# A change to a kernel

A Trainium2 kernel in raw Bass. Each change is traced through the code before it is run; then its result is given, and at the end why.

## The inputs

The reference program's inputs, by name, type and shape:

~~~text
x: float32 [1250, 1024]
src: int32 [20000]
dst: int32 [20000]
L0_gnn_W: float32 [1024, 1024]
L0_gnn_b: float32 [1024]
L0_mix_Wq: float32 [1024, 1024]
L0_mix_bq: float32 [1024]
L0_mix_Wk: float32 [1024, 1024]
L0_mix_bk: float32 [1024]
L0_mix_Wv: float32 [1024, 1024]
L0_mix_bv: float32 [1024]
L0_mix_Wo: float32 [1024, 1024]
L0_mix_bo: float32 [1024]
L0_mix_P: float32 [16, 64, 64]
L0_ffn_Wg: float32 [8, 1024, 128]
L0_ffn_Wu: float32 [8, 1024, 128]
L0_ffn_Wd: float32 [8, 128, 1024]
L0_ffn_Wr: float32 [1024, 8]
L0_ffn_temperature: float32 [1]
~~~

## The kernel

This version passes the check below. Parts that the changes do not touch are left out, as marked.

~~~python
from contextlib import ExitStack
import concourse.bass as bass
import numpy as np
from concourse import mybir
F32 = mybir.dt.float32
F32R = mybir.dt.float32r
F16 = mybir.dt.float16
I32 = mybir.dt.int32
ALU = mybir.AluOpType
ACT = mybir.ActivationFunctionType
AX_X = mybir.AxisListType.X
RMAX = bass.bass_isa.ReduceOp.max
# ... lines 13 to 15 left out
NT = (N + P - 1) // P
NP = NT * P
KC = D // P
W = D // 2
# ... lines 20 to 22 left out
NCH = (E_EDGES + 4 * P - 1) // (4 * P) * 4
# ... lines 24 to 40 left out
CHUNKS = ((0, 512), (512, 1024), (1024, 1250))
QW = (512, 512, 256)
# ... lines 43 to 58 left out
def _job_ids():
# ... lines 60 to 75 left out
    return {n: k for k, n in enumerate(names)}
JOB = _job_ids()
JOBS_DVE = {n: k for k, n in enumerate(n for n in JOB if n[0] != "q")}
# ... lines 79 to 89 left out
def gps_layer(nc, x, src, dst, wk_nat, wq_nat, pbd, bk_col, bq_col, wv_pan, bv, wh_pan, bh, wo_t, bo,
              wgu_pan, wd_pan, wr_t, temp, out):
    ctx = ExitStack()
    with ctx:
        def at(name, shape, dt, off):
            return nc.alloc_sbuf_tensor_at(name, shape, dt, offset=off)
        def sem(name):
            return ctx.enter_context(nc.semaphore(name))
# ... lines 98 to 163 left out
        mixR = [[at(f"mix{p}{j}R", [P, W], F32, off) for j, off in enumerate(mix_off[p])] for p in range(2)]
        mixL = [[at(f"mix{p}{j}L", [P, W], F32R, off) for j, off in enumerate(mix_off[p])] for p in range(2)]
# ... lines 166 to 174 left out
        cR = [at(f"cR{k}", [P, NT, P], F32, off) for k, off in enumerate(coff)]
        cL = [at(f"cL{k}", [P, NT, P], F32R, off) for k, off in enumerate(coff)]
        cH = [at(f"cH{k}", [P, NT, P], F32R, off + 5120) for k, off in enumerate(coff)]
# ... lines 178 to 193 left out
        wdH = [at(f"wd{q}H", [P, 4, W], F32R, off) for q, off in enumerate(
            (OW0, OW0 + 16384, OH, OH + 16384, OX + 20480, OW1, OW1 + 16384))]
        wdL = [at(f"wd{q}L", [P, 4, W], F32R, off) for q, off in enumerate(
            (OW0 + 8192, OW0 + 24576, OH + 8192, OH + 24576, OX + 28672, OW1 + 8192, OW1 + 24576))]
        hx_off = ((OS, OS + 8192, OS + 4096), (OS + 2048, OS + 6144, OX + 36864))
        hxH = [[at(f"hx{s}{k}H", [P, 4, P], F32R, off) for k, off in enumerate(hx_off[s])] for s in range(2)]
        hxL = [[at(f"hx{s}{k}L", [P, 4, P], F32R, off + 2048) for k, off in enumerate(hx_off[s])] for s in range(2)]
# ... lines 201 to 226 left out
        O_LOADS = ((0, 1, 0), (1, 2, 1), (2, 3, 2), (3, 4, 3), (4, 5, 12), (5, 10, 4), (10, 13, 9), (13, 14, 1),
                   (14, 15, 2), (15, 16, 3), (16, 17, 0), (17, 20, 4))
        O_LANDING = (0, 1, 2, 3, 5, 4, 5, 1, 2, 3, 0, 4)
        def ob(d):
            first, last, room = next(load for load in O_LOADS if load[0] <= d < load[1])
            room += d - first
            return ob_few[:, room, :] if room < 4 else ob_many[:, room - 4, :] if room < 12 else ob_fifth[:]
        def ob_in(d):
            n = next(n for n, load in enumerate(O_LOADS) if load[0] <= d < load[1])
# ... lines 236 to 251 left out
        MIX_MADE = ((1, 3), (3, 5), (0, 2), (2, 4))
        def down_out(d):
            return (0, d) if d < NT else (1, (d - HALF) % NT)
        ps = nc.alloc_psum_tensor("ps", [P, 8 * BANK], F32)
        def bank(b, n=BANK):
            return ps[:, b * BANK:b * BANK + n]
        def job_bank(name):
            return bank(2 + JOB[name] % 3)
# ... lines 260 to 266 left out
        in_w = [[sem(f"in_w{k}_{piece}") for piece in range(4)] for k in range(2)]
# ... lines 268 to 288 left out
        in_gu = [[sem(f"in_gu{k}_{g}") for g in range(2)] for k in range(2)]
        in_d = [sem(f"in_d{k}") for k in range(2)]
        wd_st = [sem(f"wd_st_{part}") for part in ("hi", "lo")]
# ... lines 292 to 296 left out
        ln_step = sem("ln_step")
        ln_sqrt = sem("ln_sqrt")
        xn_done = sem("xn_done")
        xn_right = sem("xn_right")
        t1_done = sem("t1_done")
        xh_done = sem("xh_done")
        xl_done = sem("xl_done")
        pan_hi = sem("pan_hi")
        pan_lo = sem("pan_lo")
        mm_done = sem("mm_done")
        ev = sem("ev")
        eq = sem("eq")
        fold_hi = sem("fold_hi")
        bias_mm = sem("bias_mm")
        bias_ev = sem("bias_ev")
        edge_step = sem("edge_step")
        range_mm = sem("range_mm")
        hot_ready = sem("hot_ready")
        hot_used = sem("hot_used")
        rest_ready = [sem(f"rest_ready{p}") for p in range(2)]
        rest_used = [sem(f"rest_used{p}") for p in range(2)]
        win_out = sem("win_out")
        acc_step = sem("acc_step")
        k_ready = sem("k_ready")
        kv_done = sem("kv_done")
        kvf = sem("kvf")
        kv_hi = sem("kv_hi")
        kv_lo = sem("kv_lo")
        deg_mm = sem("deg_mm")
# ... lines 326 to 332 stand in the diff
        h_hi = sem("h_hi")
        h_lo = sem("h_lo")
        c_own = sem("c_own")
        c_hi = sem("c_hi")
        c_lo = sem("c_lo")
        x_in = [sem(f"x_in{hf}") for hf in range(2)]
        a_done = sem("a_done")
        a_dr = sem("a_dr")
        x1s = sem("x1s")
        x2n = sem("x2n")
        t2_done = sem("t2_done")
        x2h = sem("x2h")
        x2l = sem("x2l")
        z_mm = sem("z_mm")
        z_out = sem("z_out")
        zs_mm = sem("zs_mm")
        rt = sem("rt")
        rt_act = sem("rt_act")
        wT_mm = sem("wT_mm")
        wT_out = sem("wT_out")
        gu_hi = sem("gu_hi")
        gu_lo = sem("gu_lo")
        gate_mm = sem("gate_mm")
        up_mm = sem("up_mm")
        silu_done = sem("silu_done")
        prod_step = sem("prod_step")
        wd_mix = sem("wd_mix")
        wd_hi = sem("wd_hi")
        wd_lo = sem("wd_lo")
# ... lines 362 to 379 left out
        def drained(name):
            if name[0] == "q":
                return eq, name[1] + 1
            return ev, JOBS_DVE[name] + 1
        def made(name):
            return mm_done, JOB[name] + 1
# ... lines 386 to 391 left out
        block = ctx.enter_context(nc.Block())
        @block.sync
        def _(sp):
# ... lines 395 to 400 left out
            def load_fold(f, kc):
                n = fold_index(f, kc)
                if n >= 2:
                    sp.wait_ge(*made(("fold", (n - 2) // KC, (n - 2) % KC)))
# ... lines 405 to 442 left out
            sp.wait_ge(*made(("v", 0, NT - 1)))
            load_panel(0, wv_pan[1])
            sp.wait_ge(*drained(("v", 0, NT - 1)))
# ... lines 446 to 451 left out
            sp.wait_ge(*drained(("k", 0, NT - 1)))
# ... lines 453 to 467 left out
            def load_wo(g):
                if g >= 2:
                    sp.wait_ge(*made(("m", g - 2, 1)))
# ... lines 471 to 473 left out
            def store_m(g, h):
                k = 2 * g + h
                sp.wait_ge(*drained(("m", g, h)))
                sp.dma_start(m_d[h, 0, :, M_ROWS[g], :], mH[:, k % 2, :].bitcast(F32)).then_inc(m_st[k % 2], 16)
                sp.dma_start(m_d[h, 1, :, M_ROWS[g], :], mL[:, k % 2, :].bitcast(F32)).then_inc(m_st[k % 2], 16)
            def store_mixed(n):
                k, (j, q) = n // 4, MIX_MADE[n % 4]
                sp.wait_ge(wd_hi, n + 1)
                sp.dma_start(mt_d[q - 2, 0, :, k, :], mixH[:].bitcast(F32)).then_inc(wd_st[0], 16)
                sp.wait_ge(wd_lo, n + 1)
                if n:
                    sp.wait_ge(wd_st[1], 16 * n)
                sp.dma_start(mt_d[q - 2, 1, :, k, :], mixL[k % 2][j][:].bitcast(F32)).then_inc(wd_st[1], 16)
            def store_q(j):
                m, c = j // 3, j % 3
                first, last = CHUNKS[c][0], CHUNKS[c][0] + QW[c]
                sp.wait_ge(eq, j + 1)
                if c == 2:
                    sp.wait_ge(pads, 2)
                sp.dma_start(qT_d[m, :, first:last], qF[c][:, 0:QW[c]]).then_inc(q_st[c], 16)
            for g in range(2):
                load_wo(g)
            sp.wait_ge(deg_mm, 1)
            sp.wait_ge(*drained(("k", 1, NT - 1)))
            sp.dma_start(bhb[:], bh.to_broadcast([P, D])).then_inc(in_bh, 16)
            for j in range(24):
                if 1 <= j <= KC - 2:
                    load_fold(3, j + 1)
                if j == 2:
                    sp.wait_ge(dg, 1)
                    sp.dma_start(deg_d.rearrange("(g c) -> g c", g=4), drow[:]).then_inc(deg_way, 16)
                if j == 3:
                    sp.wait_ge(deg_way, 16)
                    with nc.allow_non_contiguous_dma(reason="1280 degrees"):
                        sp.dma_start(dtmp[:, 0, :], deg_d.rearrange("(t q) -> q t", q=P)).then_inc(deg_way, 16)
                if j == 12:
                    sp.wait_ge(*made(("q", 11)))
# ... lines 511 to 519 stand in the diff
                    store_mixed(j - KC - 4)
            store_q(23)
            sp.wait_ge(*made(("q", 23)))
            load_panel(1, wh_pan[1])
            for n in range(12, 16):
                store_mixed(n)
            for p in range(2):
                sp.wait_ge(m_st[p], 32 * KC)
            def load_own(t):
                sp.dma_start(own[:, t % 4, :], c_d[t, :, t * P:(t + 1) * P]).then_inc(in_own[t % 4], 16)
            def load_mix_panel(q):
                blocks = slice(0 if q == 0 else 4, 4 if q == 0 else 8)
                for part in range(2):
                    source = mt_d[q - 2, part] if 2 <= q < 6 else m_d[q // 6, part, :, blocks, :]
                    sp.dma_start((mwH, mwL)[part][q % 2][:].bitcast(F32), source).then_inc(in_w[0][2 * (q % 2) + part], 16)
            def load_q(t):
                sp.wait_ge(*made(("h", 1, t)))
                cols = slice(t * P, (t + 1) * P)
                for k in range(2):
                    sp.dma_start(qR[k][:, :, cols], qT_d[4 * k:4 * k + 4, :, cols].rearrange("k q n -> q k n"))\
                      .then_inc(in_q[t // HALF], 16)
            for w in range(NWIN - 3, NWIN):
                sp.wait_ge(c_st[w % 3], 16 * (w // 3 + 1))
            for t in range(4):
                load_own(t)
            for n in range(NT):
                sp.wait_ge(c_own, n + 1)
                sp.dma_start(c_d[n, :, n * P:(n + 1) * P], own[:, n % 4, :]).then_inc(own_st, 16)
                if n + 4 < NT:
# ... lines 549 to 552 left out
            sp.wait_ge(*made(("h", 0, NT - 1)))
# ... lines 554 to 568 left out
            sp.wait_ge(*drained(("h", 1, NT - 1)))
            sp.wait_ge(h_lo, 2 * NT)
            sp.wait_ge(wd_st[0], 256)
            sp.wait_ge(wd_st[1], 256)
# ... lines 573 to 603 left out
            for i in range(2 * NT):
# ... lines 605 to 614 left out
                elif 13 <= i < 2 * NT - 2:
# ... lines 616 to 621 left out
            def load_wb(n):
# ... lines 623 to 625 left out
                first, last = CHUNKS[c]
                sp.dma_start(wB[n % 2][:, 0:last - first], wx_d[e:e + 1, first:last].to_broadcast([P, last - first]))\
# ... lines 628 to 631 left out
            def store_down(k, part):
                sp.wait_ge((wd_hi, wd_lo)[part], 16 + k + 1)
                sp.dma_start(wd_d[MADE[k] - 2, part], (wdH, wdL)[part][1][:].bitcast(F32)).then_inc(wd_st[part], 16)
# ... lines 635 to 637 left out
            def make_panels(n):
# ... lines 639 to 646 left out
                if n == 8:
                    store_down(1, 1)
                    sp.wait_ge(wd_st[0], 256 + 32)
# ... lines 650 to 658 left out
                if n == 14:
# ... lines 660 to 662 left out
                    sp.wait_ge(wd_st[1], 256 + 80)
# ... lines 664 to 670 left out
            def load_o(n):
                (first, last, room), (hf, t) = O_LOADS[n], down_out(O_LOADS[n][0])
                target = ob(first).unsqueeze(1) if last - first == 1 else ob_many[:, room - 4:room - 4 + last - first, :]
                source = x1_d[t:t + last - first, :, hf * W:(hf + 1) * W].rearrange("t q n -> q t n")
# ... lines 675 to 681 left out
            sp.wait_ge(wd_st[0], 256 + 80)
# ... lines 683 to 707 left out
        @block.gpsimd
        def _(pool):
# ... lines 710 to 714 left out
            def panel_lo(k, pieces=range(4)):
                for piece in pieces:
# ... lines 717 to 719 left out
                    pool.tensor_tensor(wL[k][:, kcs, :], wR[k][:, kcs, :], wH[k][:, kcs, :].bitcast(F32),
                                       ALU.subtract).then_inc(pan_lo, 1)
# ... lines 722 to 725 left out
            pool.wait_ge(consts, 7)
            pool.affine_select(out=qmask[:], in_=qmask[:], compare_op=ALU.is_ge, fill=0.0, base=0,
                               pattern=[[-WIN, 4]], channel_multiplier=1).then_inc(consts, 1)
            pool.wait_ge(consts, 8)
            pool.affine_select(out=qmask[:], in_=qmask[:], compare_op=ALU.is_ge, fill=0.0, base=WIN - 1,
                               pattern=[[WIN, 4]], channel_multiplier=-1).then_inc(consts, 1)
            for m, pattern, base, channel in ((iota[:], [[1, SRCG]], 0, 0), (iotaW[:], [[1, NWIN]], 0, 0),
                                              (rowid[:], [[P, NT]], 0, 1), (chunk[:, :, 0], [[P, 2]], -1000, 1),
                                              (chunk[:, :, 1], [[P, 2]], 1, 1)):
                pool.iota(m, pattern, base=base, channel_multiplier=channel,
                          allow_small_or_imprecise_dtypes=True).then_inc(consts, 1)
            w = 0
            for n in sorted(set(SHARE), reverse=True):
                pool.memset(share[:, w:w + SHARE.count(n)], float(n)).then_inc(consts, 1)
                w += SHARE.count(n)
            pool.wait_ge(in_bias, 32)
            wr3 = wr[:].rearrange("q (k e) -> q k e", e=NEXP)
            pool.tensor_copy(wrs[:, :, 0:NEXP], wr3).then_inc(wrs_ok, 1)
            pool.wait_ge(wrs_ok, 1)
            pool.tensor_tensor(wrs[:, :, NEXP:2 * NEXP], wr3, wrs[:, :, 0:NEXP].bitcast(F32), ALU.subtract)\
                .then_inc(wrs_ok, 1)
            split[0] += 4
            for w in range(NWIN):
                if w:
                    pool.wait_ge(acc_step, w)
                pool.wait_ge(win_out, w + 1)
                pool.tensor_tensor(acc[:], acc[:], cw[:, w % 3, :], ALU.add).then_inc(acc_step, 1)
            def wo_low(g):
# ... lines 754 to 772 stand in the diff
                pool.tensor_copy(mixH[:], mixR[k % 2][block_of][:]).then_inc(wd_hi, 1)
                pool.wait_ge(wd_hi, n + 1)
                pool.tensor_tensor(mixL[k % 2][block_of][:], mixR[k % 2][block_of][:], mixH[:].bitcast(F32), ALU.subtract)\
                    .then_inc(wd_lo, 1)
            pool.wait_ge(kv_done, 2 * NT)
            pool.memset(kvF1[:], 0.0).then_inc(pads, 1)
            pool.wait_ge(hot_used, SEEN[NWIN])
            pool.wait_ge(acc_step, NWIN)
            for w in range(NWIN - 3, NWIN):
                pool.wait_ge(c_st[w % 3], 16 * (w // 3 + 1))
            pool.memset(qF[2][:, CHUNKS[2][1] - CHUNKS[2][0]:QW[2]], 0.0).then_inc(pads, 1)
# ... lines 784 to 798 stand in the diff
            for t in range(NT):
                pool.wait_ge(in_own[t % 4], 16 * (t // 4 + 1))
                pool.tensor_tensor(own[:, t % 4, :], own[:, t % 4, :], ident[:], ALU.add).then_inc(c_own, 1)
            def add_earlier(s, d):
                g, r = d // HALF - 1, d % HALF
                pool.wait_ge(*room_in(s, d))
                pool.wait_ge(u_ok, 2 * HALF * s + (0, HALF, 0)[g] + r + 1)
                earlier = u3(s, r) if g == 1 else u2[s][:, r]
                pool.tensor_tensor(room(s, d), room(s, d), earlier, ALU.add).then_inc(o_sum, 1)
            for d in range(HALF, 2 * NT):
                add_earlier(0, d)
            def add_bias(d):
                pool.wait_ge(d_dr, d + 1)
                pool.tensor_tensor(room(0, d), room(0, d), by4(bob[:, W:D]), ALU.add).then_inc(x_in[1], 1)
            def count_low(i):
                k = C_ROOM[i]
                pool.wait_ge(c_hi, i + 1)
                pool.tensor_tensor(cL[k][:], cR[k][:], cH[k][:].bitcast(F32), ALU.subtract).then_inc(c_lo, 1)
            count_low(0)
            count_low(1)
            pool.wait_ge(in_bo, 16)
            for i in range(2 * NT):
                if i < NT:
                    add_bias(NT + i)
                if i + 2 < 2 * NT:
                    count_low(i + 2)
            def gu_low(e):
                p = e % 2
                for g in range(2):
                    pool.wait_ge(gu_hi, 2 * e + g + 1)
                    pool.tensor_tensor(guL[:, p, g], guR[:, p, g], guH[:, p, g].bitcast(F32), ALU.subtract)\
                        .then_inc(gu_lo, 1)
            def mixed_panel(k):
                first, second, target, op = ((0, 1, 1, ALU.subtract), (1, 2, 1, ALU.add), (0, 1, 0, ALU.subtract),
                                             (0, 1, 1, ALU.subtract))[k]
                if k != 2:
                    pool.wait_ge(in_d[0], 16 * (2, 3, 3, 4)[k])
                pool.tensor_tensor(wdq[target][:], wdq[first][:], wdq[second][:], op).then_inc(wd_mix, 1)
            def panel_low(k):
                source, high, low = ((0, 1, 1), (1, 1, 1), (1, 1, 1), (0, 1, 1), (1, 1, 1), (1, 0, 0), (3, 1, 1))[k]
                pool.wait_ge(wd_hi, 16 + k + 1)
# ... lines 840 to 846 stand in the diff
            pool.wait_ge(a_done, 2 * NT)
            for k in range(2):
                pool.memset(hT[k][:, :, N:NP], 0.0).then_inc(pads, 1)
            gu_low(2)
            mixed_panel(0)
            panel_low(0)
            panel_low(1)
            gu_low(3)
            mixed_panel(1)
            panel_low(2)
            mixed_panel(2)
            gu_low(4)
            panel_low(3)
            gu_low(5)
            mixed_panel(3)
            panel_low(4)
            gu_low(6)
            panel_low(5)
            panel_low(6)
            gu_low(7)
            for d in range(HALF, 2 * NT):
                add_earlier(1, d)
        @block.scalar
        def _(act):
            act.dma_start(xb[:, 0, W:D], x[0][:, W:D]).then_inc(in_x[0], 16)
            first_panel(act, 0)
            first_panel(act, 2)
            act.dma_start(xb[:, 2, :], x[2]).then_inc(in_x[2], 16)
# ... lines 875 to 892 left out
            def fold_high(f, kc):
                name = ("fold", f, kc)
                act.wait_ge(*made(name))
                act.activation(wH[(1, 1, 0, 1)[f]][:, kc, :], job_bank(name), ACT.Copy).then_inc(fold_hi, 1)
# ... lines 897 to 935 left out
            def features(hf, t):
                act.wait_ge(*drained(("k", hf, t)))
# ... lines 938 to 951 left out
            def q_feature(j):
                m, c, name = j // 3, j % 3, ("q", j)
                n = CHUNKS[c][1] - CHUNKS[c][0]
                act.wait_ge(*made(name))
# ... lines 956 to 959 left out
                act.activation(qF[c][:, 0:n], job_bank(name)[:, 0:n], ACT.Relu, scale=1.0 / HD ** 0.5,
                               bias=bqf[:, m:m + 1]).then_inc(eq, 1)
            def wo_high(g):
                act.wait_ge(in_wo[g % 2], 16 * (g // 2 + 1))
                if g >= 2:
                    act.wait_ge(*made(("m", g - 2, 1)))
                act.activation(woH[g % 2][:], woR[g % 2][:], ACT.Copy).then_inc(wo_hi, 1)
            def m_high(g, h):
                k, name = 2 * g + h, ("m", g, h)
                act.wait_ge(*made(name))
                if k >= 2:
                    act.wait_ge(m_st[k % 2], 32 * (k // 2))
                act.activation(mH[:, k % 2, :], job_bank(name), ACT.Copy).then_inc(m_hi, 1)
# ... lines 973 to 997 left out
            def h_high(hf, t):
                if (hf, t) == (0, 8):
                    act.wait_ge(wd_st[1], 256)
                act.wait_ge(*drained(("h", hf, t)))
# ... lines 1002 to 1008 left out
            def token_high(s, i):
# ... lines 1010 to 1012 left out
                elif q == 0:
                    act.wait_ge(prod_step, 24)
                elif q in (1, 4):
# ... lines 1016 to 1019 left out
                if s == 0 and i == 0:
                    act.wait_ge(own_st, 160)
                    act.wait_ge(wd_st[0], 256)
                    act.wait_ge(wd_lo, 16)
                if s == 0 and i == 1:
                    act.wait_ge(wd_st[1], 256)
# ... lines 1026 to 1089 left out
            def z_evac(k):
                first, last = ((0, 4), (4, 7), (7, 10))[k]
                act.wait_ge(z_mm, k + 1)
                if k == 0:
                    act.wait_ge(c_lo, 2 * NT)
                act.wait_ge(a_done, 2 * NT)
                act.activation(zTs[:, first * P:last * P], bank((4, 7, 4)[k])[0:2 * NEXP, 0:(last - first) * P],
                               ACT.Copy).then_inc(z_out, 1)
            z_evac(0)
            z_evac(1)
            for h in range(2):
                x2_hi(NT - 1, h)
            z_evac(2)
            for g in range(2):
                gu_high(1, g)
            def gate(n):
                c = n % 3
                cols = CHUNKS[c][1] - CHUNKS[c][0]
                act.wait_ge(gate_mm, n + 1)
                if n >= 2:
                    act.wait_ge(prod_step, 2 * (n - 2) + 2)
                act.activation(sil[:, n % 2, 0:cols], bank(PAIR[n % 4][0], cols), ACT.Silu).then_inc(silu_done, 1)
            def panel_high(k):
                source, target = ((0, 1), (1, 1), (1, 1), (0, 1), (1, 1), (1, 0), (3, 1))[k]
                if k == 0:
                    act.wait_ge(in_d[0], 32)
                elif k == 5:
                    act.wait_ge(in_d[0], 80)
# ... lines 1118 to 1124 stand in the diff
                    act.wait_ge(wd_st[0], 256 + 80)
                if k:
                    act.wait_ge(wd_lo, 16 + (k if k < 6 else 5))
                act.activation(wdH[target][:], wdq[source][:], ACT.Copy).then_inc(wd_hi, 1)
            act.wait_ge(rt, 5)
            act.activation(r_inh, r_c, ACT.Exp, scale=-1.0).then_inc(rt_act, 1)
            act.wait_ge(rt, 10)
            act.activation(r_w, r_dist, ACT.Exp, scale=-1.0 / 0.1).then_inc(rt_act, 1)
            act.activation(r_fb, r_dist, ACT.Exp, scale=-1.0 / 0.3).then_inc(rt_act, 1)
            act.wait_ge(wT_mm, 1)
            act.activation(wT[:], bank(4)[0:NT * NEXP, 0:P], ACT.Copy).then_inc(wT_out, 1)
            gate(0)
            for n in range(24):
                e, c = n // 3, n % 3
                if n + 1 < 24:
                    gate(n + 1)
                if c == 2 and e + 2 < NEXP:
                    for g in range(2):
                        gu_high(e + 2, g)
                if n in (3, 4, 7, 9, 12, 15, 16):
                    panel_high((3, 4, 7, 9, 12, 15, 16).index(n))
                if n in (20, 21):
                    token_high(1, n - 20)
            for i in range(2, 7 * HALF):
                token_high(1, i)
                if 3 <= i < 3 + HALF:
                    first_product_out(1, i - 3)
        @block.vector
        def _(dve):
# ... lines 1154 to 1158 left out
            def refine(value, y, t, out_y, step, s):
# ... lines 1160 to 1163 left out
                dve.tensor_scalar(t, t, -0.5, 1.5, ALU.mult, ALU.add).then_inc(step, 1)
# ... lines 1165 to 1167 left out
            def refine_row(value, y, t, out_y, step, s):
                dve.tensor_scalar(t, y, y, value, ALU.mult, ALU.mult).then_inc(step, 1)
                dve.wait_ge(step, s + 1)
                dve.tensor_scalar(t, t, -0.5, 1.5, ALU.mult, ALU.add).then_inc(step, 1)
# ... lines 1172 to 1174 left out
            def ln1_stats(t):
# ... lines 1176 to 1182 left out
                dve.tensor_scalar(st[:, 14:15], st[:, 13:14], EPS, None, ALU.add).then_inc(ln_step, 1)
# ... lines 1184 to 1193 left out
            def x_low(t, halves=range(2)):
                for h in halves:
                    dve.wait_ge(xh_done, 2 * t + h + 1)
                    cols = (slice(None), slice(4 * h, 4 * h + 4), slice(t * P, (t + 1) * P))
                    dve.tensor_tensor(xnL[cols], t1_bank(t, h).rearrange("q (k n) -> q k n", k=4),
                                      xnH[cols].bitcast(F32), ALU.subtract).then_inc(xl_done, 1)
            def v_out(hf, t):
                name = ("v", hf, t)
                dve.wait_ge(*made(name))
# ... lines 1203 to 1206 left out
                dve.tensor_tensor(vst[:, t, :], job_bank(name), bvb[:], ALU.add).then_inc(ev, 1)
            def k_out(hf, t):
                name = ("k", hf, t)
                dve.wait_ge(*made(name))
# ... lines 1211 to 1214 left out
                dve.tensor_tensor(ktmp[:, t % 2, :], job_bank(name), kbb[:], ALU.add).then_inc(ev, 1)
            def fold_low(f, kc):
                name, w = ("fold", f, kc), (1, 1, 0, 1)[f]
                dve.wait_ge(fold_hi, fold_index(f, kc) + 1)
                dve.tensor_tensor(wL[w][:, kc, :], job_bank(name), wH[w][:, kc, :].bitcast(F32), ALU.subtract)\
                   .then_inc(ev, 1)
            def edges_convert():
# ... lines 1222 to 1226 left out
                edge(dve.tensor_tensor(dmin[:], dmin[:], d5F[:], ALU.add))
                assert es[0] == EDGE_MIN
            def edges_keys():
# ... lines 1230 to 1234 left out
                for g in (2, 3):
                    edge(dve.scalar_tensor_tensor(out=srcG[:], in0=srcF[:], scalar=float(g * SRCG), in1=srcG[:],
                                                  op0=ALU.is_ge, op1=ALU.add))
                edge(dve.scalar_tensor_tensor(out=key2[:, 0:NCH], in0=srcG[:], scalar=-float(SRCG), in1=srcF[:],
                                              op0=ALU.mult, op1=ALU.add))
                edge(dve.scalar_tensor_tensor(out=key1[:, 0:NCH], in0=srcG[:], scalar=float(WIN), in1=d31F[:],
                                              op0=ALU.mult, op1=ALU.add))
                edge(dve.scalar_tensor_tensor(out=key1[:, 0:NCH], in0=d5F[:], scalar=512.0, in1=key1[:, 0:NCH],
                                              op0=ALU.mult, op1=ALU.add))
# ... lines 1244 to 1259 left out
            def edges_row():
                dve.wait_ge(range_mm, 3)
                edge(dve.tensor_scalar(row4[:, 0, :], bank(5)[0:1, 0:NWIN], 1000.0, float(NCH - 1), ALU.add, ALU.min))
                edge(dve.tensor_tensor(row4[:, 2, :], row4[:, 0, :], share[:], ALU.add))
                edge(dve.scalar_tensor_tensor(out=row4[:, 1, :], in0=row4[:, 2, :], scalar=1.0,
                                              in1=bank(5)[0:1, NWIN:2 * NWIN], op0=ALU.add, op1=ALU.max))
# ... lines 1266 to 1272 left out
            dve.tensor_scalar(xn[:, 0, W:D], xb[:, 0, W:D], lnw[:, 0, 18:19], lnw[:, 0, 19:20], ALU.mult, ALU.add)\
# ... lines 1274 to 1302 left out
            def hot_pair(target1, target2, w, column, ready):
                dve.tensor_scalar(target1, iota[:, 0:P], key1[:, column], -512.0 * w, ALU.subtract, ALU.is_equal)
                dve.tensor_scalar(target2, iota[:], key2[:, column], None, ALU.is_equal).then_inc(ready, 1)
            def one_hots(w, begin, end):
                dve.load(span, rng[0:1, w, :])
                first = dve.snap(span[0], min_val=0, max_val=NCH - 1)
                stop = dve.snap(span[1], min_val=2, max_val=NCHX - 1)
                closes = end == SEEN[w + 1]
                def counted(n):
                    if n >= RING:
                        dve.wait_ge(hot_used, n - RING + 1)
                    hot_pair(hot1[:, n % RING, :], hot2[:, n % RING, :], w, bass.ds(first + (n - SEEN[w]), 1), hot_ready)
# ... lines 1315 to 1319 left out
                with dve.Fori(first + SHARE[w], stop) as j:
# ... lines 1321 to 1323 left out
                    dve.reg_add(rests[p], rests[p], 1)
                counted(end - 1)
            def kv_out(hf):
                target = (kvF0, kvF1)[hf]
                dve.wait_ge(kv_done, (hf + 1) * NT)
                if hf:
                    dve.wait_ge(pads, 1)
                for k in range(2):
                    own = slice(k * HD, (k + 1) * HD)
                    dve.tensor_copy(target[own, :, own], bank(5, 4 * HD).rearrange("q (g m) -> q g m", g=4)[own, :, :])\
                       .then_inc(kvf, 1)
            for s in range(NT, 4 * NT):
                t = s % NT
                if s == NT + 1:
                    dve.wait_ge(xn_done, NT)
                    dve.wait_ge(t1_done, 2 * NT)
                for portion in PORTIONS.get(s, ()):
                    one_hots(*portion)
                if NT + 4 <= s < NT + 8:
                    kcs = slice(2 * (t - 4), 2 * (t - 4) + 2)
                    dve.wait_ge(pan_hi, t + 1)
                    dve.tensor_tensor(wL[0][:, kcs, :], wR[0][:, kcs, :], wH[0][:, kcs, :].bitcast(F32), ALU.subtract)\
                       .then_inc(pan_lo, 1)
                if s // NT % 2:
                    k_out(s // NT // 2, t)
                else:
                    if t == 0:
                        kv_out(0)
# ... lines 1352 to 1366 stand in the diff
            for j in range(24):
                if j < KC:
                    fold_low(3, j)
                else:
                    m_low((j - KC) // 2, (j - KC) % 2)
                if j == 0:
                    for hf in range(2):
                        own = slice(4 * hf, 4 * hf + 4)
                        dve.wait_ge(kv_hi, hf + 1)
                        dve.tensor_tensor(kvL[:, own, :], (kvF0, kvF1)[hf][:], kvH[:, own, :].bitcast(F32), ALU.subtract)\
                           .then_inc(kv_lo, 1)
                if j == 1:
                    dve.wait_ge(deg_mm, 1)
                    dve.tensor_scalar(drow[:], bank(6)[0:4, 0:SRCG], 1.0, None, ALU.add).then_inc(dg, 1)
                if j == 5:
                    dve.wait_ge(deg_way, 32)
                    dve.tensor_reduce(degi[:, 0:1], dtmp[:, 0, :], AX_X, ALU.max).then_inc(dg_max, 1)
                if j == 8:
                    dve.wait_ge(dg_sqrt, 1)
                    dve.reciprocal(dtmp[:, 2, :], dtmp[:, 1, :]).then_inc(dg, 1)
                    dve.wait_ge(dg, 2)
                    refine(dtmp[:, 0, :], dtmp[:, 2, :], dtmp[:, 3, :], dis[:], dg, 2)
                    dve.wait_ge(dg_max, 2)
                    dve.tensor_scalar(flag[:], degi[:, 1:2], float(EXACT_COUNT), None, ALU.is_gt).then_inc(dg_max, 1)
            def h_out(hf, t):
                name, k = ("h", hf, t), hf * NT + t
                dve.wait_ge(*made(name))
                if k >= 2:
                    dve.wait_ge(h_hi, k - 1)
                dve.tensor_tensor(htmp[:, t % 2, :], job_bank(name), bhb[:, hf * W:(hf + 1) * W], ALU.add)\
                   .then_inc(ev, 1)
            def h_low(hf, t):
                dve.wait_ge(h_hi, hf * NT + t + 1)
                if (hf, t) == (0, 0):
                    dve.wait_ge(wd_st[1], 192)
                if (hf, t) == (0, 4):
                    dve.wait_ge(wd_st[0], 256)
                    dve.wait_ge(wd_lo, 16)
                if (hf, t) == (0, 7):
                    dve.wait_ge(wd_st[1], 256)
# ... lines 1407 to 1412 left out
                dve.scalar_tensor_tensor(out=low, in0=source, scalar=dis[:, t:t + 1], in1=high.bitcast(F32),
                                         op0=ALU.mult, op1=ALU.subtract).then_inc(h_lo, 1)
            def token_low(s, i):
                dve.wait_ge(hx_hi, 7 * HALF * s + i + 1)
                dve.tensor_tensor(hxL[s][i % 3][:], hx_source(s, i), hxH[s][i % 3][:].bitcast(F32), ALU.subtract)\
                   .then_inc(hx_lo, 1)
            def first_sums(s, r):
                if s == 0:
                    dve.wait_ge(in_q[1], 32 * HALF)
                dve.tensor_tensor(hs1[s][:, r], tokens(s, 0, r + HALF), tokens(s, 1, r + HALF), ALU.add).then_inc(hs, 1)
                dve.wait_ge(hs, 4 * HALF * s + 2 * r + 1)
                dve.tensor_tensor(hs2[s][:, r], hs1[s][:, r], tokens(s, 0, r), ALU.subtract).then_inc(hs, 1)
            def third_sum(s, r):
                dve.tensor_tensor(tokens(s, 0, r + HALF), tokens(s, 0, r), tokens(s, 0, r + HALF), ALU.subtract).then_inc(hs, 1)
            def fourth_sum(s, r):
                dve.tensor_tensor(tokens(s, 1, r), tokens(s, 1, r), hs2[s][:, r], ALU.subtract).then_inc(hs, 1)
            def result(s, d, group):
# ... lines 1430 to 1433 left out
                dve.tensor_tensor(room(s, d), by4(down_bank(group, d % HALF)), room(s, d), ALU.add).then_inc(d_dr, 1)
            def product_out(s, j):
# ... lines 1436 to 1441 left out
                elif q == 2:
                    dve.wait_ge(p1_out, HALF * s + r + 1)
                    dve.tensor_tensor(u2[s][:, r], by4(down_bank(1, r)), u2[s][:, r], ALU.add).then_inc(u_ok, 1)
                elif q == 3:
                    dve.wait_ge(u_ok, 2 * HALF * s + r + 1)
                    dve.tensor_tensor(u3(s, r), by4(down_bank(2, r)), u2[s][:, r], ALU.add).then_inc(u_ok, 1)
# ... lines 1448 to 1474 left out
            def add_bias(t):
                dve.wait_ge(in_bo, 16)
                dve.wait_ge(d_dr, t + 1)
                dve.tensor_tensor(x1_rows(0, t), x1_rows(0, t), by4(bob[:, 0:W]), ALU.add).then_inc(x_in[0], 1)
            def add_sums(i):
# ... lines 1480 to 1482 left out
                dve.scalar_tensor_tensor(out=x1_rows(hf, t), in0=by4(bank(5 + i % 2)), scalar=dis[:, t:t + 1],
                                         in1=x1_rows(hf, t), op0=ALU.mult, op1=ALU.add).then_inc(a_dr, 1)
# ... lines 1485 to 1488 left out
            def ln2(t):
# ... lines 1490 to 1493 left out
                dve.tensor_scalar(st[:, 14:15], st[:, 13:14], EPS, None, ALU.add).then_inc(x1s, 1)
# ... lines 1495 to 1501 left out
            def x2_low(t):
                for h in range(2):
# ... lines 1504 to 1509 left out
                    dve.tensor_tensor(low, by4(bank(2 * (t % 2) + h)), high.bitcast(F32),
                                      ALU.subtract).then_inc(x2l, 1)
# ... lines 1512 to 1537 left out
            route(dve.tensor_tensor(by_tile(zlog[:]), by_tile(zlog[:]), sums[:, :, 1, :], ALU.add))
# ... lines 1539 to 1541 left out
            route(dve.tensor_scalar(r_inh, r_inh, 1.0, None, ALU.add))
            route(dve.reciprocal(r_inh, r_inh))
            route(dve.tensor_scalar(r_dist, r_inh, CENTER, None, ALU.subtract))
            route(dve.tensor_scalar(r_c, r_inh, -1.0, CENTER, ALU.mult, ALU.add))
# ... lines 1546 to 1551 left out
            route(dve.tensor_reduce(r_s, by_tile(r_w), AX_X, ALU.add))
# ... lines 1553 to 1557 left out
            for k in range(2):
# ... lines 1559 to 1563 left out
                if k == 0:
                    route(dve.tensor_copy(r_mask, r_eq))
                    route(dve.scalar_tensor_tensor(out=r_c, in0=r_eq, scalar=-2.0, in1=r_c, op0=ALU.mult,
                                                   op1=ALU.add))
            route(dve.tensor_tensor(r_mask, r_mask, r_eq, ALU.add))
            route(dve.tensor_tensor(r_fb, r_fb, r_mask, ALU.mult))
            def normalise(m):
                route(dve.tensor_reduce(r_s, by_tile(m), AX_X, ALU.add))
# ... lines 1572 to 1576 left out
            route(dve.tensor_scalar(r_none, r_none, -1.0, 1.0, ALU.mult, ALU.add))
            route(dve.tensor_tensor(by_tile(r_w), by_tile(r_w), spread(r_none), ALU.mult))
            route(dve.tensor_tensor(r_w, r_w, r_fb, ALU.add))
# ... lines 1580 to 1582 left out
            def product(n):
# ... lines 1584 to 1593 left out
                first, last = CHUNKS[c]
                dve.tensor_tensor(hT[n // 12][:, n // 3 % 4, first:last], prd[:, n % 2, 0:cols], sil[:, n % 2, 0:cols],
# ... lines 1596 to 1603 left out
        @block.tensor
        def _(pe):
# ... lines 1606 to 1619 left out
            def free_bank(name):
                if JOB[name] >= 3:
                    pe.wait_ge(*drained(JOB_NAMES[JOB[name] - 3]))
            def rows(name, t, w, ready=None):
                free_bank(name)
                target, cols = job_bank(name), slice(t * P, (t + 1) * P)
# ... lines 1626 to 1634 left out
            def fold(f, kc):
# ... lines 1636 to 1638 left out
                for g in range(4):
                    mm = pe.matmul(job_bank(name)[:, g * P:(g + 1) * P], foldin[:, n % 2, g, :],
# ... lines 1641 to 1650 left out
            def chunk_windows():
                pe.wait_ge(edge_step, EDGE_MIN)
                for a, m in enumerate((d5F, dmin)):
# ... lines 1654 to 1670 left out
            def products(t, terms, kcs):
                target, cols = job_bank(("v", 0, t)), slice(t * P, (t + 1) * P)
# ... lines 1673 to 1719 left out
            def window(w, begin, end):
# ... lines 1721 to 1734 left out
                first = pe.snap(span[0], min_val=0, max_val=NCH - 1)
                stop = pe.snap(span[1], min_val=2, max_val=NCHX - 1)
                with pe.Fori(first + SHARE[w], stop):
# ... lines 1738 to 1756 left out
            for s in range(NT, 4 * NT):
                t, hf = s % NT, s // NT // 2
                if s // NT % 2:
                    if t == 0:
                        pe.wait_ge(*drained(("fold", hf, KC - 1)))
# ... lines 1762 to 1773 left out
            def columns(name, m, c, w):
                free_bank(name)
                first, last = CHUNKS[c]
                target, block_cols = job_bank(name)[:, 0:last - first], slice(m % 4 * P, (m % 4 + 1) * P)
                for kc in range(KC):
                    pe.matmul(target, wH[w][:, kc, block_cols], xnH[:, kc, first:last], start=(kc == 0), stop=False)
                    pe.matmul(target, wH[w][:, kc, block_cols], xnL[:, kc, first:last], start=False, stop=False)
                    mm = pe.matmul(target, wL[w][:, kc, block_cols], xnH[:, kc, first:last], start=False,
                                   stop=(kc == KC - 1))
                mm.then_inc(mm_done, 1)
            def mixed(g, h):
# ... lines 1785 to 1789 left out
                pe.matmul(job_bank(name), kvH[:, M_ROWS[g], :], woH[g % 2][:, cols], start=True, stop=False)
                pe.matmul(job_bank(name), kvH[:, M_ROWS[g], :], woL[g % 2][:, cols], start=False, stop=False)
                pe.matmul(job_bank(name), kvL[:, M_ROWS[g], :], woH[g % 2][:, cols], start=False, stop=True)\
# ... lines 1793 to 1796 left out
            for j in range(24):
                m, c = j // 3, j % 3
                if j == 0:
                    pe.wait_ge(*drained(("fold", 2, KC - 1)))
                if j == 12:
                    pe.wait_ge(*drained(("fold", 3, KC - 1)))
# ... lines 1803 to 1813 left out
            def bank_is_free(s, q, r):
# ... lines 1815 to 1817 left out
                elif q == 4:
                    pe.wait_ge(u_ok, sums + HALF + r + 1)
                elif q == 6:
                    pe.wait_ge(d_dr, results + 2 * HALF + r + 1)
                elif n < 8 and s == 0:
                    if n >= 4:
                        pe.wait_ge(*drained(("h", 1, NT - 1)))
                elif n < 8:
                    pe.wait_ge(silu_done, 21 + n // 2)
                    pe.wait_ge(prod_step, 2 * (20 + n // 2) + 1)
                elif n - 8 < HALF:
                    pe.wait_ge(d_dr, results + n - 8 + 1)
                elif n - 8 < 2 * HALF:
# ... lines 1831 to 1833 left out
            def seven_products(s, q, r):
# ... lines 1835 to 1839 left out
                elif r == 0 and q < 2:
                    pe.wait_ge(wd_lo, 16 + 6 + q)
                elif r == 0:
# ... lines 1843 to 1877 left out
                for h in range(2):
                    pe.wait_ge(x2n, 2 * t + h + 1)
                    if t >= 2:
                        pe.wait_ge(x2l, 2 * (t - 2) + h + 1)
                    for k in range(4):
                        kc = 4 * h + k
                        mm = pe.transpose(bank(2 * (t % 2) + h)[:, k * P:(k + 1) * P], xz[h][t % 2][:, k * P:(k + 1) * P], ident[:])
                    mm.then_inc(t2_done, 1)
            def router(k):
                first, last = ((0, 4), (4, 7), (7, 10))[k]
                cols, n = slice(first * P, last * P), (last - first) * P
                target = bank((4, 7, 4)[k])
                pe.wait_ge(x2l, 2 * last)
                if k == 0:
                    pe.wait_ge(wrs_ok, 2)
                if k == 2:
                    pe.wait_ge(z_out, 1)
                for kc in range(KC):
                    pe.matmul(target[0:2 * NEXP, 0:n], wrs[:, kc, :], x2H(kc)[:, cols], start=(kc == 0), stop=False)
                    mm = pe.matmul(target[0:NEXP, 0:n], wrs[:, kc, 0:NEXP], x2L(kc)[:, cols], start=False,
                                   stop=(kc == KC - 1))
                mm.then_inc(z_mm, 1)
            def logits(k):
                first, last = ((0, 4), (4, 7), (7, 10))[k]
                pe.wait_ge(z_out, 2 if k == 0 else k + 1)
                for t in range(first, last):
                    mm = pe.transpose(bank(7)[:, 2 * t * NEXP:2 * (t + 1) * NEXP], zTs[:, t * P:(t + 1) * P],
                                      ident[0:2 * NEXP, 0:2 * NEXP])
# ... lines 1906 to 1912 stand in the diff
            for i in range(2 * NT):
                aggregate(i)
                if i >= NT + 2:
                    x2_transposes(i - NT - 2)
            x2_transposes(NT - 2)
            def expert(n, g):
                e, c = n // 3, n % 3
                p, (first, last) = e % 2, CHUNKS[c]
                target = bank(PAIR[n % 4][g], last - first)
                if c == 0:
                    pe.wait_ge(gu_lo, 2 * e + g + 1)
                if n >= 4 and g == 0:
                    pe.wait_ge(silu_done, n - 3)
                    pe.wait_ge(prod_step, 2 * (n - 4) + 1)
                for kc in range(KC):
                    high, low = guH[:, p, g, kc, :], guL[:, p, g, kc, :]
                    pe.matmul(target, high, x2H(kc)[:, first:last], start=(kc == 0), stop=False)
                    pe.matmul(target, high, x2L(kc)[:, first:last], start=False, stop=False)
                    mm = pe.matmul(target, low, x2H(kc)[:, first:last], start=False, stop=(kc == KC - 1))
                mm.then_inc((gate_mm, up_mm)[g], 1)
            router(0)
            router(1)
            pe.wait_ge(a_dr, 2 * NT)
            x2_transposes(NT - 1)
            pe.wait_ge(x2l, 2 * (NT - 1))
            expert(0, 0)
            logits(0)
            router(2)
# ... lines 1941 to 1978 left out
def kernel(**inputs):
# ... lines 1980 to 1984 left out
    for k, a in enumerate(_layouts(np, **{name: np.asarray(a) for name, a in inputs.items()})):
# ... lines 1986 to 1992 left out
~~~

## The check

Each version is built for the chip and then run in the instruction-level simulator with its race detector on. The run must end, and the outputs must be finite and agree with the reference within bounds. A version can fail by a data race, a semaphore race, a deadlock, NaN or inf, wrong values, a read of memory that it has not written, or a refusal by the build. The simulator fills memory that was never written with NaN and refuses most reads of bytes that still belong to an earlier tile.

## Change 1, to the kernel above

~~~diff
--- before.py
+++ after.py
@@ -326,7 +326,7 @@
         dg = sem("dg")
         dg_sqrt = sem("dg_sqrt")
         dg_max = sem("dg_max")
-        m_raw = sem("m_raw")
+        mix_sums = sem("mix_sums")
         wo_hi = sem("wo_hi")
         wo_lo = sem("wo_lo")
         m_hi = sem("m_hi")
@@ -511,9 +511,9 @@
                     load_panel(0, wh_pan[0])
                 if j >= KC:
                     g, h = (j - KC) // 2, (j - KC) % 2
-                    store_m(g, h)
                     if h == 1 and g + 2 < KC:
                         load_wo(g + 2)
+                    store_m(g, h)
                 if j >= 1:
                     store_q(j - 1)
                 if j >= KC + 4:
@@ -754,19 +754,9 @@
                 pool.wait_ge(wo_hi, g + 1)
                 pool.tensor_tensor(woL[g % 2][:], woR[g % 2][:], woH[g % 2][:].bitcast(F32), ALU.subtract)\
                     .then_inc(wo_lo, 1)
-            def mixed_sums(k):
-                rooms = mixR[k % 2]
-                pool.wait_ge(m_raw, 4 * k + 4)
-                for n, (first, second, target, op) in enumerate(((3, 1, 1, ALU.subtract), (1, 0, 0, ALU.add),
-                                                                 (3, 0, 3, ALU.subtract), (2, 0, 2, ALU.subtract))):
-                    if n in (1, 2):
-                        pool.wait_ge(wd_mix, 4 * k + n)
-                    pool.tensor_tensor(rooms[target][:], rooms[first][:], rooms[second][:], op).then_inc(wd_mix, 1)
             def mixed_blocks(n):
                 k, block_of = n // 4, MIX_MADE[n % 4][0]
-                if n % 4 == 0:
-                    mixed_sums(k)
-                pool.wait_ge(wd_mix, 4 * k + 4)
+                pool.wait_ge(mix_sums, 7 * k + 7)
                 if n:
                     pool.wait_ge(wd_lo, n)
                     pool.wait_ge(wd_st[0], 16 * n)
@@ -784,15 +774,15 @@
             for j in range(24):
                 if j < 2:
                     wo_low(j)
-                if j >= KC + 2 and (j - KC) % 2 == 0 and (j - KC) // 2 + 1 < KC:
-                    wo_low((j - KC) // 2 + 1)
                 if j == 6:
                     pool.wait_ge(dg_max, 1)
                     pool.partition_all_reduce(degi[:, 1:2], degi[:, 0:1], P, RMAX).then_inc(dg_max, 1)
+                if j >= KC + 4:
+                    mixed_blocks(j - KC - 4)
+                if j >= KC + 2 and (j - KC) % 2 == 0 and (j - KC) // 2 + 1 < KC:
+                    wo_low((j - KC) // 2 + 1)
                 if j in (15, 17, 19, 21):
                     panel_lo(0, ((j - 15) // 2,))
-                if j >= KC + 4:
-                    mixed_blocks(j - KC - 4)
             for n in range(12, 16):
                 mixed_blocks(n)
             panel_lo(1)
@@ -840,7 +830,7 @@
                 if 1 <= k < 5:
                     pool.wait_ge(wd_st[1], 256 + 16 * k)
                 if k:
-                    pool.wait_ge(wd_mix, 16 + (0, 1, 2, 3, 4, 4, 4)[k])
+                    pool.wait_ge(wd_mix, (0, 1, 2, 3, 4, 4, 4)[k])
                 pool.tensor_tensor(wdL[low][:], wdq[source][:], wdH[high][:].bitcast(F32), ALU.subtract).then_inc(wd_lo, 1)
             for e in range(2):
                 gu_low(e)
@@ -1118,7 +1108,7 @@
                 elif k == 6:
                     act.wait_ge(in_d[1], 16)
                 else:
-                    act.wait_ge(wd_mix, 16 + k)
+                    act.wait_ge(wd_mix, k)
                 if k in (1, 3, 4):
                     act.wait_ge(wd_st[0], 256 + 16 * k)
                 if k == 6:
@@ -1352,15 +1342,34 @@
                     v_out(1, t)
                 if s >= 2 * NT and 1 <= t <= KC:
                     fold_low(s // NT - 1, t - 1)
+            def mix_block(k):
+                round_of, place, ps_of = k // 4, k % 4, job_bank(("m", k // 2, k % 2))
+                rooms, n = mixR[round_of % 2], 7 * round_of
+                if place == 0:
+                    if round_of >= 2:
+                        dve.wait_ge(wd_st[1], 16 * (4 * (round_of - 2) + 3))
+                    dve.tensor_copy(rooms[0][:], ps_of).then_inc(mix_sums, 1)
+                elif place == 1:
+                    dve.tensor_copy(rooms[1][:], ps_of).then_inc(mix_sums, 1)
+                    dve.wait_ge(mix_sums, n + 1)
+                    dve.tensor_tensor(rooms[3][:], ps_of, rooms[0][:], ALU.subtract).then_inc(mix_sums, 1)
+                elif place == 2:
+                    if round_of >= 2:
+                        dve.wait_ge(wd_st[1], 16 * (4 * (round_of - 2) + 4))
+                    dve.wait_ge(mix_sums, n + 3)
+                    dve.tensor_tensor(rooms[2][:], ps_of, rooms[3][:], ALU.add).then_inc(mix_sums, 1)
+                else:
+                    dve.wait_ge(mix_sums, n + 4)
+                    dve.tensor_tensor(rooms[1][:], ps_of, rooms[1][:], ALU.subtract).then_inc(mix_sums, 1)
+                    dve.tensor_tensor(rooms[0][:], ps_of, rooms[3][:], ALU.subtract).then_inc(mix_sums, 1)
+                    dve.tensor_tensor(rooms[2][:], rooms[2][:], ps_of, ALU.subtract).then_inc(mix_sums, 1)
             def m_low(g, h):
                 k, name = 2 * g + h, ("m", g, h)
+                dve.wait_ge(*made(name))
+                mix_block(k)
                 dve.wait_ge(m_hi, k + 1)
                 if k >= 2:
                     dve.wait_ge(m_st[k % 2], 32 * (k // 2))
-                if k >= 8:
-                    entry = [block for block, _ in MIX_MADE].index(k % 4)
-                    dve.wait_ge(wd_st[1], 16 * (k // 4 * 4 - 8 + entry + 1))
-                dve.tensor_copy(mixR[k // 4 % 2][k % 4][:], job_bank(name)).then_inc(m_raw, 1)
                 dve.tensor_tensor(mL[:, k % 2, :], job_bank(name), mH[:, k % 2, :].bitcast(F32), ALU.subtract)\
                    .then_inc(ev, 1)
             kv_out(1)
@@ -1906,7 +1915,6 @@
                 mm.then_inc(zs_mm, 1)
             pe.wait_ge(dg_max, 3)
             big = pe.value_load(flag[0:1, 0:1], min_val=0, max_val=1)
-            pe.wait_ge(*drained(("h", 1, NT - 1)))
             for q in range(7):
                 for r in range(HALF):
                     seven_products(0, q, r)
~~~

### Trace

1. Hunks in order.
   - `m_raw` is replaced by `mix_sums`.
   - On sync, `load_wo(g + 2)` moves ahead of `store_m(g, h)` (woR, m_d, m_st).
   - On gpsimd, `mixed_sums` goes. `mixed_blocks` waits `mix_sums >= 7*k+7` (mixR, mixH, mixL, wd_mix).
   - In the gpsimd loop, `mixed_blocks` now precedes `wo_low` and `panel_lo`.
   - `panel_low` and `panel_high` drop the offset 16 on `wd_mix`.
   - On vector, `mix_block` makes the sums from PSUM, ahead of the `m_hi` wait.
   - On tensor, the wait on the last h job before `seven_products` is removed.

2. Is the algebra the same? With blocks m0..m3, the old steps give r1 = m3-m1, r0 = m3-m1+m0, r3 = m3-r0 = m1-m0, r2 = m2-r0 = m2-m3+m1-m0. The new ones give r0 = m0 and r1 = m1, then r3 = m1-m0, r2 = m2+m1-m0, r1 = m3-m1, r0 = m3-r3 = m3-m1+m0, r2 = m2+m1-m0-m3. All four rooms agree up to fp32 rounding, and `MIX_MADE` reads them in the same places.

3. Do the counts of `mix_sums` fit? Places 0, 1, 2, 3 add 1, 2, 1, 3, which is 7 a round. Round 0 stands at 1, 3, 4, 7; round 3 starts at 21 and ends at 28. Place 1 reads r0 behind `n + 1`. Place 2 reads r3 behind `n + 3`. Place 3 reads r1, r2 and r3 behind `n + 4`, which covers all four earlier results. Its three writes go to r1, r0 and r2, and none reads another's result. The Trainium skill's VectorE page says a same-engine read after write needs a semaphore; each one here has it. The only incrementer is VectorE, whose queue is strict FIFO.

4. Are rooms reused too early? Round 2 returns to parity 0. The stores of round 0 run in block order 1, 3, 0, 2. `store_mixed` waits for `wd_st[1] >= 16*n` before it issues the next low store, so the counts are sequential. Place 0 waits for 48, meaning blocks 1, 3 and 0 are out, and so covers r0, r1 and the early r3. Place 2 waits for 64, covering r2. Round 3 waits for 112 and 128. The low write itself precedes the store through `wd_lo`. The early write of r3 in these rounds is therefore closed.

5. In rounds 0 and 1 r3 is written at k = 1 and 5, formerly at 3 and 7, and without that block's `m_hi`. `mix_off` and its earlier tenants are left out. By then VectorE has passed `kv_done`, the fold jobs and the matching m job. No printed line shows a live tenant in those bytes.

6. Does gpsimd read finished sums? `mixed_blocks(0)` waits for 7 and `mixed_blocks(4)` for 14, each the whole round. The in-place low write destroys a raw room only after every sum that used it.

7. Can the new gpsimd order deadlock? At j=12, `mixed_blocks(0)` needs m(1,1), which needs only `wo_low(1)`. `wo_low(3)` follows. At j=14, `mixed_blocks(2)` needs `wd_st[0] >= 32` from sync j=13, whose `store_m(2,1)` needs `wo_low(2)`, done at j=10. At j=16, `mixed_blocks(4)` needs k=7 and thus `wo_low(3)`. At j=20, `mixed_blocks(8)` needs k=11, so `wo_low(5)`, done at j=16. At j=23, `mixed_blocks(11)` needs sync j=22, k=14, so `wo_low(7)`, done at j=20. The last four need 28. VectorE at k=8 waits for 48, from sync j=14; at k=12 for 112, from sync j=18; at k=14 for 128, from sync j=19. No cycle. `panel_lo` only comes later, and its users are h jobs after the loop.

8. Is `load_wo(g+2)` safe earlier? It waits `made(("m", g, 1))`, and that matmul consumed woH and woL of g, so both readers of woR[g%2] have finished. The former drained wait protected mH/mL, not woR. Lines 471 to 473 are left out.

9. `wd_mix` now counts only the four `mixed_panel` results. ScalarE waits for 1 to 4, and gpsimd for 1, 2, 3, 4, 4, 4. Removing 16 from each matches the 16 lost increments. Any use inside left-out lines cannot be checked.

10. Are operands legal? Each new tensor_tensor has one PSUM and one SBUF input, 512 wide, fp32, and writes SBUF. That meets the rule of at most one PSUM tensor input on VectorE. `made(name)` now stands before `mix_block`, so the bank is written. The sums precede the `ev` increment on the same FIFO engine, so the next PE writer of the bank stays behind them.

11. Do VectorE and ScalarE read one bank together? `m_high` reads `job_bank(name)` after `made(name)`, and `mix_block` now reads it after the same event, with `m_hi` waited only later. Nothing orders the two reads. The Trainium skill's PSUM page says even read against read on one bank and quadrant raises a collision on silicon and can return wrong data. The check, however, is the simulator's race detector. Both accesses are reads and no byte changes, and the skill does not say whether that detector counts them. This stays open and is the chief risk.

12. Does the removed PE wait matter? `bank_is_free` still has `if n >= 4: pe.wait_ge(*drained(("h", 1, NT - 1)))`. The first four products lack it. Job banks are 2 to 4. For s=1, n//2 pairs with experts 20 to 23, hence PAIR[0] to PAIR[3]; n < 4 uses PAIR[0] and PAIR[1]. `expert(0, 0)` is issued while router and logits hold banks 4 and 7 and transpose 9 holds 2 and 3, which points to PAIR[0] outside the job banks. PAIR[1] is not printed, but the guard at exactly n >= 4 fits job banks in the second half. The product's SBUF operands should come behind hx and panel waits, partly left out.

13. Weighing: algebra, counts, room reuse, progress and renumbering all close. The riskiest new accesses are the unordered VectorE and ScalarE reads of an m bank; no line orders them, only the absence of a write makes them harmless to values. If the detector counts paired reads as a bank conflict, the failure would be B, from the first m job. The early tensor products are the second risk, largely closed by the n >= 4 guard. The forecast is a pass, with moderate confidence.

Verdict before the run: it passes the check (chance of passing: 64 in 100).

### Result

The version failed with a data race.

~~~text
PsumBankConflict: PSUM bank conflict (core 0): Activation READ(ps) and the earlier DVE READ(ps) both use PSUM bank 2, partitions 0-31, and nothing orders them: the earlier instruction is DVE instruction #666 and engine Activation is only synchronized with DVE instructions through #664.
Prior Instruction I-6267 : DVE TensorCopy wait:S[mm_done]>=82 out=[dt.float32@mix00R_132_set:[[512, 128], [1, 512]]] in=[dt.float32@ps_set+1024:[[4096, 128], [1, 512]]]  update:S[mix_sums]++1
Current Instruction I-1994 : ACT Activation wait:S[mm_done]>=82 out=[dt.float32r@mH_117_set:[[1024, 128], [1, 512]]] in=[dt.float32@ps_set+1024:[[4096, 128], [1, 512]], 0, 1, 0] func=ActivationFunctionType.Copy  update:S[m_hi]++1
~~~

## Trying a fix

Step 11 found this: DVE #666 is `mix_block(0)`'s `tensor_copy`, the Activation is `m_high(0, 0)`, both behind `mm_done` 82 on bank 2. The repair must order these reads; putting the existing `m_hi` wait before `mix_block(k)` orders every block's reads.

~~~diff
--- before.py
+++ after.py
@@ -1367,6 +1367,6 @@
                 k, name = 2 * g + h, ("m", g, h)
                 dve.wait_ge(*made(name))
+                dve.wait_ge(m_hi, k + 1)
                 mix_block(k)
-                dve.wait_ge(m_hi, k + 1)
                 if k >= 2:
                     dve.wait_ge(m_st[k % 2], 32 * (k // 2))
~~~

Each m bank is now read by ScalarE first, then by VectorE for the sums and `mL`, before `ev` frees it. No count changes. `m_high` needs only the matmul and the store of block k - 2, so no cycle appears. The remaining risk is a fault the first one hid: the removed tensor wait before `seven_products`, or a tenant of `mix_off`, both resting on left-out lines. A pass is more likely than not. Chance of passing: 77 in 100.

The patched version passed the check.

The pass confirms that ordering VectorE's reads behind `m_hi` cures the conflict; the patched version was not run on a chip. Given up is the overlap of the sums with ScalarE's copy of the same block. The sums stay on VectorE, and the `made` wait stays but is now implied by `m_hi`. The removed tensor wait passed with the rest and was not tested alone; the forecast's doubt about it and about `mix_off` was a guess at left-out lines.

## Why change 1 failed

The deciding rule is on the Trainium skill's PSUM page: two engines may not access one bank and quadrant at once, two reads included. Before the change, `m_hi` preceded VectorE's raw copy, so ScalarE's read was complete. The page measured ScalarE-read with VectorE-read raising `PSUM_COLLISION` on 20 of 20 executes, and colliding readers mostly got wrong data, so reads that overlap in time would be a fault on a chip too; this kernel was not run on one.

The trace in hindsight. Step 11 found the exact pair: "Nothing orders the two reads." It left the pair open as the chief risk, but weighed against a failure that "Both accesses are reads and no byte changes". That is true of the bytes and does not excuse the pair, because the rule that step 11 cites covers two reads. The check names a race detector without limiting it to bytes. Step 13 named the failure as a possibility but went wrong with "only the absence of a write makes them harmless to values", against the page, which reports wrong data for colliding reads.

Step 12 leans on a guessed `PAIR` for the removed tensor wait; the patched version also lacks that wait and passed, so no fault shows there in the simulator. The other counts recheck: 7 per round, 48 and 64 in round 2, 112 and 128 in round 3.

To carry over. When a change moves one engine's access to a PSUM bank ahead of the wait that ordered it against another engine's access to the same bank and quadrant, look for other waits that order the two, in either direction. Without them the two can meet, which is a bank conflict even when both only read.
